# A change to a kernel

A Trainium2 kernel in Tile. Each change is traced through the code before it is run; then its result is given, and at the end why.

## The inputs

The reference program's inputs, by name, type and shape:

~~~text
x: float32 [64, 128, 256]
ctx_768: float32 [64, 128, 192]
L0_xattn_w_q: float32 [256, 1024]
L0_xattn_w_k: float32 [192, 1024]
L0_xattn_w_v: float32 [192, 1024]
L0_xattn_w_o: float32 [1024, 256]
L0_xattn_b_o: float32 [256]
L0_ffn_gate: float32 [256, 8]
L0_ffn_W1: float32 [8, 256, 512]
L0_ffn_b1: float32 [8, 512]
L0_ffn_W2: float32 [8, 512, 256]
L0_ffn_b2: float32 [8, 256]
~~~

## The kernel

This version passes the check below.

~~~python
from contextlib import ExitStack
import concourse.bass as bass
import concourse.tile as tile
from concourse import mybir
from concourse.bass import ts
from concourse.masks import make_identity
from concourse._compat import with_exitstack
F32 = mybir.dt.float32
FR = mybir.dt.float32r
BF = mybir.dt.bfloat16
I32 = mybir.dt.int32
AF = mybir.ActivationFunctionType
ALU = mybir.AluOpType
AX = mybir.AxisListType
PSUM = bass.MemoryType.PSUM
TB = 384
@with_exitstack
def xattn_moe_kernel(
    ctx: ExitStack,
    tc: tile.TileContext,
    x: bass.AP,
    context: bass.AP,
    w_q: bass.AP,
    w_k: bass.AP,
    w_v: bass.AP,
    w_o: bass.AP,
    b_o: bass.AP,
    gate: bass.AP,
    W1: bass.AP,
    b1: bass.AP,
    W2: bass.AP,
    b2: bass.AP,
    out: bass.AP,
):
    nc = tc.nc
    P = 128
    B, S, D = x.shape
    C = context.shape[2]
    INNER = w_q.shape[1]
    DH = 64
    E, _, H = W1.shape
    G = 4
    NG = B // G
    T = G * S
    ND = D // P
    CB = C - P
    NI = INNER // P
    NH = H // P
    SCALE = DH ** -0.5
    EPS = 1e-5
    NTOK = B * S
    AHEAD = 4 * TB
    REG = NTOK - 2 * T + AHEAD
    NB = (2 * NTOK + E * (TB - 1)) // TB
    NBU = 2 * NTOK // TB + E // 2
    NBA = 7
    NT = TB // P
    assert NB % 2 == NBU % 2 and AHEAD >= 2 * T + TB
    RW = D + E + 1
    TOK = D + E
    keep = ctx.enter_context(tc.tile_pool(name="keep", bufs=1))
    slots = nc.dram_tensor("slots", (E * REG + TB, RW), F32, kind="Internal").ap()
    ident = keep.tile([P, P], F32, name="ident")
    make_identity(nc, ident)
    b1T = keep.tile([P, NH, E], F32, name="b1T")
    free = keep.tile([P, E], F32, name="free")
    for e in range(E):
        nc.gpsimd.memset(free[:, e : e + 1], float(e * REG))
    empty = keep.tile([P, NT, RW], F32, name="empty")
    nc.gpsimd.memset(empty, 0.0)
    def empties():
        emptyi = keep.tile([P, NT], I32, name="emptyi")
        nc.gpsimd.iota(emptyi, pattern=[[1, NT]], base=NTOK, channel_multiplier=NT)
        nc.vector.tensor_copy(empty[:, :, TOK], emptyi)
        nc.sync.dma_start(out=slots[E * REG :].rearrange("(p i) d -> p i d", i=NT), in_=empty)
        nc.sync.dma_start(out=out[NTOK:].rearrange("(p i) d -> p i d", i=NT), in_=empty[:, :, 0:D])
    small = ctx.enter_context(tc.tile_pool(name="small", bufs=2))
    rows = ctx.enter_context(tc.tile_pool(name="rows", bufs=1))
    order = keep.tile([P, G, E], F32, name="order")
    for e in range(E):
        nc.gpsimd.memset(order[:, :, e : e + 1], float(E - e))
    ones = keep.tile([P, P], BF, name="ones")
    nc.vector.memset(ones, 1.0)
    tri = keep.tile([P, P], BF, name="tri")
    nc.gpsimd.affine_select(
        out=tri, in_=ones, pattern=[[1, P]], compare_op=ALU.is_gt, fill=0.0, base=0, channel_multiplier=-1
    )
    toki = rows.tile([P, NG * G], I32, tag="nT", name="toki")
    nc.gpsimd.iota(toki, pattern=[[P, NG * G]], base=0, channel_multiplier=1)
    tok = keep.tile([P, NG * G], F32, name="tok")
    nc.vector.tensor_copy(tok, toki)
    half = keep.tile([P, G], F32, name="half")
    nc.gpsimd.memset(half, -0.5)
    QP = P // 4
    wg = keep.tile([P, ND, QP], F32, name="wg")
    nc.gpsimd.memset(wg, 0.0)
    def layernorm(xs, dst, name):
        mv = small.tile([P, G, 2], F32, tag="mv", name=f"mv_{name}")
        for t in range(G):
            st = small.tile([P, 6], F32, tag="st", name=f"st_{name}_{t}")
            nc.vector.bn_stats(st, xs[:, t, :])
            nc.vector.bn_aggr(mv[:, t, :], st)
        rs = small.tile([P, G], F32, tag="rs", name=f"rs_{name}")
        nc.vector.tensor_scalar(rs, mv[:, :, 1], EPS, None, ALU.add)
        nc.gpsimd.tensor_tensor(rs, rs, half, ALU.pow)
        for t in range(G):
            last = nc.vector.tensor_scalar(
                dst[:, t, 0:D], xs[:, t, :], mv[:, t, 0:1], rs[:, t : t + 1], ALU.subtract, ALU.mult
            )
        return last
    def flat(p):
        return p.rearrange("p t s -> p (t s)")
    scaled = []
    def best(g, n, score):
        m = small.tile([P, G], F32, tag="m", name=f"m{n}_{g}")
        nc.vector.tensor_reduce(m, score, AX.X, ALU.max)
        key = small.tile([P, G, E], F32, tag="key", name=f"key{n}_{g}")
        nc.vector.tensor_tensor(key, score, m.unsqueeze(2).to_broadcast([P, G, E]), ALU.is_equal)
        nc.vector.tensor_tensor(key, key, order, ALU.mult)
        km = small.tile([P, G], F32, tag="km", name=f"km{n}_{g}")
        nc.vector.tensor_reduce(km, key, AX.X, ALU.max)
        hot = small.tile([P, G, E], F32, tag=f"hot{n}", name=f"hot{n}_{g}")
        nc.vector.tensor_tensor(hot, key, km.unsqueeze(2).to_broadcast([P, G, E]), ALU.is_equal)
        return hot
    def dispatch(g, xs):
        row = rows.tile([P, G, RW], F32, tag="row", name=f"row_{g}")
        with tc.issue_after(layernorm(xs, row, f"f{g}").ins):
            nc.vector.tensor_copy(row[:, :, TOK], tok[:, ts(g, G)])
        nc.scalar.dma_start(
            out=out[g * T : (g + 1) * T].rearrange("(t p) d -> p t d", p=P), in_=xs
        )
        yield
        nT = rows.tile([P, ND, T], F32, tag="nT", name=f"nT_{g}")
        for c in range(ND):
            pt = ps_tr.tile([P, G, P], F32, tag="tr", name=f"np_{g}_{c}")
            for t in range(G):
                nc.tensor.transpose(pt[:, t, :], row[:, t, ts(c, P)], ident)
            (nc.scalar.copy if c == 0 else nc.vector.tensor_copy)(nT[:, c], flat(pt))
        yield
        pl = ps_mm.tile([P, T // 2], F32, tag="mm", name=f"pl_{g}")
        for h in range(2):
            for c in range(ND):
                nc.tensor.matmul(
                    pl[ts(2 * h + c, QP)], wg[:, c], nT[:, c, ts(h, T // 2)], start=True, stop=True
                )
        lg = nT[:, 0, 0 : T // 2]
        nc.scalar.copy(lg, pl)
        yield
        pg = ps_mm.tile([P, 2, P], F32, tag="mm", name=f"pg_{g}")
        for k in range(2):
            nc.tensor.transpose(pg[:, k], lg[:, ts(k, P)], ident)
        yield
        raw = small.tile([P, G, E], F32, tag="praw", name=f"praw_{g}")
        pgv = pg.rearrange("p k (h c e) -> p h k e c", h=2, c=ND)
        for h in range(2):
            nc.vector.tensor_reduce(raw[:, ts(h, 2)], pgv[:, h, :, 0:E], AX.X, ALU.add)
        m = small.tile([P, G], F32, tag="gm", name=f"gm_{g}")
        nc.vector.tensor_reduce(m, raw, AX.X, ALU.max)
        nc.vector.tensor_tensor(raw, raw, m.unsqueeze(2).to_broadcast([P, G, E]), ALU.subtract)
        nc.scalar.activation(raw, raw, AF.Exp)
        s = small.tile([P, G], F32, tag="gs", name=f"gs_{g}")
        nc.vector.tensor_reduce(s, raw, AX.X, ALU.add)
        nc.vector.reciprocal(s, s)
        nc.vector.tensor_tensor(raw, raw, s.unsqueeze(2).to_broadcast([P, G, E]), ALU.mult)
        hot1 = best(g, 1, raw)
        rest = small.tile([P, G, E], F32, tag="rest", name=f"rest_{g}")
        nc.vector.scalar_tensor_tensor(rest, hot1, -2.0, raw, ALU.mult, ALU.add)
        hot2 = best(g, 2, rest)
        both = small.tile([P, G + 1, E], BF, tag="both", name=f"both_{g}")
        nc.gpsimd.memset(both[:, G], 0.0)
        nc.vector.tensor_tensor(both[:, 0:G], hot1, hot2, ALU.add)
        for _ in range(2 if g == NG - 1 else 1):
            yield
        pr = ps_mm.tile([P, G + 1, E], F32, tag="mm", name=f"pr_{g}")
        nc.tensor.matmul(pr, tri, both, start=True, stop=False)
        for t in range(1, G + 1):
            last = t == G
            nc.tensor.matmul(pr[:, t:, :], ones, both[:, : G + 1 - t, :], start=False, stop=last)
        slot = small.tile([P, G, E], F32, tag="slot", name=f"slot_{g}")
        nc.vector.tensor_tensor(
            slot, pr[:, 0:G, :], free.unsqueeze(1).to_broadcast([P, G, E]), ALU.add
        )
        nc.vector.tensor_tensor(free, pr[:, G, :], free, ALU.add)
        nc.vector.tensor_tensor(raw, raw, both[:, 0:G], ALU.mult)
        nc.vector.tensor_reduce(s, raw, AX.X, ALU.add)
        nc.vector.tensor_scalar(s, s, 1e-12, None, ALU.max)
        nc.vector.reciprocal(s, s)
        nc.vector.tensor_tensor(
            row[:, :, D : D + E], raw, s.unsqueeze(2).to_broadcast([P, G, E]), ALU.mult
        )
        yield
        sel = small.tile([P, 2, G], F32, tag="sel", name=f"sel_{g}")
        for n, hot in ((0, hot1), (1, hot2)):
            nc.vector.tensor_tensor(hot, hot, slot, ALU.mult)
            nc.vector.tensor_reduce(sel[:, n, :], hot, AX.X, ALU.add)
        idx = small.tile([P, 2, G], I32, tag="idx", name=f"idx_{g}")
        nc.vector.tensor_copy(idx, sel)
        for k in range(2 * G):
            if k in (2, 5) or g == NG - 1:
                yield
            t, n = divmod(k, 2)
            with tc.issue_after(scaled[-1]):
                d = nc.gpsimd.indirect_dma_start(
                    out=slots,
                    out_offset=bass.IndirectOffsetOnAxis(ap=idx[:, n, t : t + 1], axis=0),
                    in_=row[:, t, :],
                    in_offset=None,
                )
            tc.add_to_no_dep_group("dispatch", d.ins)
            tc.declare_no_dep(d.ins, group="dispatch", reason="each token and choice has its own slot")
            if g >= NG - 2:
                tc.add_to_no_dep_group("last", d.ins)
    ps_mm = ctx.enter_context(tc.tile_pool(name="ps_mm", bufs=4, space=PSUM))
    ps_tr = ctx.enter_context(tc.tile_pool(name="ps_tr", bufs=2, space=PSUM))
    NK = -(-NTOK // TB)
    def numbered(meta, pattern, base, name):
        i = meta.tile([P] + [n for _, n in pattern], I32, tag="numbers", name=f"{name}i")
        nc.gpsimd.iota(i, pattern=pattern, base=base, channel_multiplier=0)
        f = meta.tile([P] + [n for _, n in pattern], F32, name=name)
        nc.vector.tensor_copy(f, i)
        return f
    def schedule(meta, n, count, begin, name):
        cum = meta.tile([P, E + 1], F32, name=f"cum{name}")
        nc.vector.memset(cum[:, 0:1], 0.0)
        nc.vector.tensor_copy(cum[:, 1:], count)
        for e in range(1, E):
            nc.vector.tensor_tensor(cum[:, e + 1 : e + 2], cum[:, e + 1 : e + 2], cum[:, e : e + 1], ALU.add)
        blk = numbered(meta, [[1, n], [0, E + 1]], 0, f"blk{name}")
        ge = meta.tile([P, n, E + 1], F32, name=f"ge{name}")
        nc.vector.tensor_tensor(ge, blk, cum.unsqueeze(1).to_broadcast([P, n, E + 1]), ALU.is_ge)
        hot = meta.tile([P, n, E], F32, name=f"hot{name}")
        nc.vector.tensor_tensor(hot, ge[:, :, 0:E], ge[:, :, 1:], ALU.subtract)
        shift = meta.tile([P, E], F32, name=f"shift{name}")
        nc.vector.scalar_tensor_tensor(shift, cum[:, 0:E], -float(TB), begin, ALU.mult, ALU.add)
        first = meta.tile([P, n, E], F32, name=f"first{name}")
        nc.vector.scalar_tensor_tensor(
            first, blk[:, :, 0:E], float(TB), shift.unsqueeze(1).to_broadcast([P, n, E]), ALU.mult, ALU.add
        )
        nc.vector.tensor_tensor(first, first, hot, ALU.mult)
        nos = meta.tile([P, 2, n], F32, name=f"nos{name}")
        nc.vector.tensor_reduce(nos[:, 0, :], first, AX.X, ALU.add)
        nc.vector.scalar_tensor_tensor(
            nos[:, 0, :], ge[:, :, E], float(E * REG), nos[:, 0, :], ALU.mult, ALU.add
        )
        nc.vector.tensor_reduce(nos[:, 1, :], ge[:, :, 1:E], AX.X, ALU.add)
        nosi = meta.tile([P, 2, n], I32, name=f"nosi{name}")
        nc.vector.tensor_copy(nosi, nos)
        return hot, nosi
    def multiples(meta, base, op, name):
        lim = numbered(meta, [[REG, E], [TB, NK]], base, f"lim{name}")
        nc.vector.tensor_tensor(lim, lim, free.unsqueeze(2).to_broadcast([P, E, NK]), op)
        count = meta.tile([P, E], F32, name=f"count{name}")
        nc.vector.tensor_reduce(count, lim, AX.X, ALU.add)
        return count
    plan = {}
    def prefill():
        freei = keep.tile([P, E], I32, name="freei")
        nc.vector.tensor_copy(freei, free)
        for e in range(E):
            r = nc.sync.value_load(freei[0:1, e : e + 1], min_val=e * REG, max_val=e * REG + NTOK - 2 * T)
            d = nc.sync.dma_start(
                out=slots[bass.ds(r, AHEAD), :].rearrange("(n p i) d -> p n (i d)", i=NT, p=P),
                in_=empty.rearrange("p i d -> p (i d)").unsqueeze(1).to_broadcast([P, AHEAD // TB, NT * RW]),
            )
            tc.add_to_no_dep_group("fill", d.ins)
            tc.declare_no_dep(d.ins, group="fill", reason="each expert has its own region")
    def rest(meta):
        done = meta.tile([P, E], F32, name="done")
        nc.vector.tensor_reduce(done, plan["A"][0].rearrange("p n e -> p e n"), AX.X, ALU.add)
        count = multiples(meta, 0, ALU.is_lt, "B")
        total = meta.tile([P, 1], F32, name="total")
        nc.vector.tensor_reduce(total, count, AX.X, ALU.add)
        plan["used"] = meta.tile([P, 1], I32, name="used")
        nc.vector.tensor_copy(plan["used"], total)
        nc.vector.tensor_tensor(count, count, done, ALU.subtract)
        begin = meta.tile([P, E], F32, name="begin")
        nc.vector.scalar_tensor_tensor(begin, done, float(TB), plan["start"], ALU.mult, ALU.add)
        plan["B"] = schedule(meta, NB - NBA, count, begin, "B")
    def of(b, what):
        hot, nosi = plan["A" if b < NBA else "B"]
        return (hot if what == "hot" else nosi), (b if b < NBA else b - NBA)
    behind = []
    def numbers(b):
        nosi, k = of(b, "nosi")
        r = nc.sync.value_load(nosi[0:1, 0, k : k + 1], min_val=0, max_val=E * REG)
        e = nc.sync.value_load(nosi[0:1, 1, k : k + 1], min_val=0, max_val=E - 1)
        return r, e
    def fetch(b):
        with tc.issue_after(behind[-1]) if behind else ExitStack():
            r, e = numbers(b)
        w1 = wpool.tile([P, ND, H], F32, tag="w1", name=f"w1_{b}")
        nc.sync.dma_start(
            out=w1,
            in_=W1[bass.ds(e, 1)].rearrange("o (c p) h -> p (o c) h", p=P),
        )
        xb = bpool.tile([P, NT, RW], F32, tag="xb", name=f"xb_{b}")
        d = nc.sync.dma_start(out=xb, in_=slots[bass.ds(r, TB), :].rearrange("(p i) d -> p i d", i=NT))
        if b < NBA:
            tc.declare_no_dep(d.ins, group="last", reason="full blocks end before the last groups' slots")
        behind.append(d.ins)
        return xb, w1, e
    def fetch_second(b, e):
        w2 = wpool.tile([P, NH, D], F32, tag="w2", name=f"w2_{b}")
        nc.sync.dma_start(
            out=w2,
            in_=W2[bass.ds(e, 1)].rearrange("o (c p) d -> p (o c) d", p=P),
        )
        bb = wpool.tile([P, D], F32, tag="bb", name=f"bb_{b}", bufs=3)
        nc.sync.dma_start(out=bb, in_=b2[bass.ds(e, 1)].rearrange("o d -> (o d)").partition_broadcast(P))
        return w2, bb
    def split(hi, lo, src):
        nc.scalar.copy(hi, src)
        nc.vector.tensor_tensor(lo, src, hi.bitcast(F32), ALU.subtract)
    def prepare_first(b, xb, w1):
        x_hi = bpool.tile([P, ND, TB], FR, tag="x_hi", name=f"bx_hi_{b}")
        x_lo = bpool.tile([P, ND, TB], FR, tag="x_lo", name=f"bx_lo_{b}")
        w_hi = wpool.tile([P, ND, H], FR, tag="w1_hi", name=f"w1_hi_{b}")
        w_lo = wpool.tile([P, ND, H], FR, tag="w1_lo", name=f"w1_lo_{b}")
        bias = bpool.tile([P, NH], F32, tag="bias", name=f"bias_{b}")
        gt = bpool.tile([P, NT], F32, tag="gt", bufs=4, name=f"gt_{b}")
        tk = bpool.tile([P, NT], I32, tag="tk", bufs=4, name=f"tk_{b}")
        def parts():
            for c in range(ND):
                pt = ps_tr.tile([P, TB], F32, tag="tr", name=f"bxp_{b}_{c}")
                for t in range(NT):
                    nc.tensor.transpose(pt[:, ts(t, P)], xb[:, t, ts(c, P)], ident)
                split(x_hi[:, c], x_lo[:, c], pt)
                split(w_hi[:, c], w_lo[:, c], w1[:, c])
                if c == 0:
                    hot, k = of(b, "hot")
                    bs = bpool.tile([P, NH, E], F32, tag="bs", name=f"bs_{b}")
                    nc.vector.tensor_tensor(
                        bs, b1T, hot[:, k].unsqueeze(1).to_broadcast([P, NH, E]), ALU.mult
                    )
                    nc.vector.tensor_reduce(bias, bs, AX.X, ALU.add)
                if c == 1:
                    hot, k = of(b, "hot")
                    gs = bpool.tile([P, NT, E], F32, tag="gs", name=f"gs_{b}")
                    nc.vector.tensor_tensor(
                        gs, xb[:, :, D : D + E], hot[:, k].unsqueeze(1).to_broadcast([P, NT, E]), ALU.mult
                    )
                    nc.vector.tensor_reduce(gt, gs, AX.X, ALU.add)
                    nc.vector.tensor_copy(tk, xb[:, :, TOK])
                yield
        return (x_hi, x_lo, w_hi, w_lo, bias), (gt, tk), parts()
    def prepare_second(b, w2):
        w_hi = wpool.tile([P, NH, D], FR, tag="w2_hi", name=f"w2_hi_{b}")
        w_lo = wpool.tile([P, NH, D], FR, tag="w2_lo", name=f"w2_lo_{b}")
        def parts():
            for c in range(ND):
                half = ts(c, NH // ND)
                split(w_hi[:, half], w_lo[:, half], w2[:, half])
                yield
        return (w_hi, w_lo), parts()
    def first_layer(b, n, x_hi, x_lo, w_hi, w_lo, bias):
        ph = ps_mm.tile([P, TB], F32, tag="mm", name=f"ph_{b}_{n}")
        for c in range(ND):
            terms = [(w_hi, x_hi), (w_hi, x_lo), (w_lo, x_hi)]
            for k, (w, a) in enumerate(terms):
                nc.tensor.matmul(
                    ph, w[:, c, ts(n, P)], a[:, c], start=(c + k == 0), stop=(c == ND - 1 and k == 2)
                )
        h = hp.tile([P, TB], F32, tag="h", name=f"h_{b}_{n}")
        nc.scalar.activation(h, ph, AF.Relu, bias=bias[:, n : n + 1])
        h_hi = hp.tile([P, TB], FR, tag=f"h_hi{n}", name=f"h_hi_{b}_{n}")
        nc.scalar.activation(h_hi, ph, AF.Relu, bias=bias[:, n : n + 1])
        h_lo = hp.tile([P, TB], FR, tag=f"h_lo{n}", name=f"h_lo_{b}_{n}")
        nc.vector.tensor_tensor(h_lo, h, h_hi.bitcast(F32), ALU.subtract)
        return h_hi, h_lo
    def second_layer(b, t, hs, bb, w_hi, w_lo, gt, tk):
        y = bpool.tile([P, D], F32, tag="y", name=f"y_{b}_{t}", bufs=3)
        pool, tag = (ps_y, "y") if t < 2 else (ps_mm, "mm")
        py = pool.tile([P, D], F32, tag=tag, name=f"py_{b}_{t}")
        for n in range(NH):
            h_hi, h_lo = hs[n]
            terms = [(h_hi, w_hi), (h_hi, w_lo), (h_lo, w_hi)]
            for k, (a, w) in enumerate(terms):
                nc.tensor.matmul(
                    py, a[:, ts(t, P)], w[:, n], start=(n + k == 0), stop=(n == NH - 1 and k == 2)
                )
        nc.vector.tensor_tensor(y, py, bb, ALU.add)
        nc.gpsimd.tensor_tensor(y, y, gt[:, t : t + 1].to_broadcast([P, D]), ALU.mult)
        d = nc.gpsimd.indirect_dma_start(
            out=out,
            out_offset=bass.IndirectOffsetOnAxis(ap=tk[:, t : t + 1], axis=0),
            in_=y,
            in_offset=None,
            compute_op=ALU.add,
        )
        tc.add_to_no_dep_group(f"combine{b}", d.ins)
        tc.declare_no_dep(d.ins, group=f"combine{b}", reason="an expert has a token once")
    def experts(begin, end):
        behind.clear()
        got = {b: fetch(b) for b in range(begin, begin + 2)}
        w2, bb = fetch_second(begin, got[begin][2])
        first, gated, parts = prepare_first(begin, *got[begin][:2])
        yield
        for _ in parts:
            yield
        pend = None
        for b in range(begin, end):
            got.pop(b)
            if b + 2 < end:
                got[b + 2] = fetch(b + 2)
            second, parts2 = prepare_second(b, w2)
            if b + 1 < end:
                following, gated2, parts = prepare_first(b + 1, *got[b + 1][:2])
            hs = []
            for n in range(NH):
                hs.append(first_layer(b, n, *first))
                next(parts if n < ND else parts2, None)
                if pend is not None and n > 0:
                    second_layer(pend[0], n - 1, *pend[1:])
                yield
            pend = (b, hs, bb) + second + gated
            if b + 1 < end:
                w2, bb = fetch_second(b + 1, got[b + 1][2])
            first, gated = following, gated2
        for t in range(NT):
            second_layer(pend[0], t, *pend[1:])
    with ExitStack() as ctx1:
        const = ctx1.enter_context(tc.tile_pool(name="const", bufs=1))
        xpool = ctx1.enter_context(tc.tile_pool(name="xpool", bufs=2))
        one = ctx1.enter_context(tc.tile_pool(name="one", bufs=1))
        two = ctx1.enter_context(tc.tile_pool(name="two", bufs=2))
        early = ctx1.enter_context(ExitStack())
        inputs = early.enter_context(tc.tile_pool(name="inputs", bufs=1, side="right"))
        inputs2 = early.enter_context(tc.tile_pool(name="inputs2", bufs=2, side="right"))
        ps_sc = early.enter_context(tc.tile_pool(name="ps_sc", bufs=1, space=PSUM))
        def load_x(g):
            xs = xpool.tile([P, G, D], F32, tag="x", name=f"x_{g}")
            nc.sync.dma_start(out=xs, in_=x[g * G : (g + 1) * G].rearrange("b p d -> p b d"))
            return xs
        def load_context(g):
            cs = inputs.tile([P, G, 2 * P], F32, tag="ctx", name=f"ctx_{g}")
            src = context[g * G : (g + 1) * G].rearrange("b p d -> p b d")
            nc.sync.dma_start(out=cs[:, :, 0:C], in_=src)
            nc.sync.dma_start(out=cs[:, :, C : C + CB], in_=src[:, :, P:C])
            return cs
        def halves(dst_hi, dst_lo, src, scale=1.0):
            nc.scalar.mul(dst_hi, src, scale)
            nc.vector.scalar_tensor_tensor(dst_lo, src, scale, dst_hi.bitcast(F32), ALU.mult, ALU.subtract)
        def weights(n, parts, scale=1.0):
            hi = inputs.tile([P, 2, INNER], FR, name=f"w{n}_hi")
            lo = inputs.tile([P, 2, INNER], FR, name=f"w{n}_lo")
            def columns():
                for k in range(2):
                    cols = ts(k, INNER // 2)
                    raw = two.tile([P, 2, INNER // 2], F32, tag="at", bufs=3, name=f"w{n}_{k}")
                    for r, c, src in parts:
                        nc.sync.dma_start(out=raw[r, c], in_=src[:, cols])
                    yield
                    halves(hi[:, :, cols], lo[:, :, cols], raw, scale)
                    yield
            return (hi, lo), columns()
        def query_weights():
            return weights("q", [(slice(0, P), c, w_q[ts(c, P)]) for c in range(ND)], SCALE)
        def context_weights(n, w):
            lower, upper = slice(0, CB), slice(CB, P)
            return weights(n, [(slice(0, P), 0, w[0:P]), (lower, 1, w[P:C]), (upper, 1, w[P:C])])
        def output_weights():
            hi = const.tile([P, NI, D], FR, name="wo_hi")
            lo = const.tile([P, NI, D], FR, name="wo_lo")
            wov = w_o.rearrange("(c p) n -> p c n", p=P)
            for c in range(2):
                raw = two.tile([P, NI // 2, D], F32, tag="at", bufs=3, name=f"wo_{c}")
                nc.sync.dma_start(out=raw, in_=wov[:, ts(c, NI // 2)])
                halves(hi[:, ts(c, NI // 2)], lo[:, ts(c, NI // 2)], raw)
            return hi, lo
        def first_bias():
            b1r = const.tile([E * NH, P], F32, name="b1r")
            nc.sync.dma_start(out=b1r, in_=b1.rearrange("e (c p) -> (e c) p", p=P))
            b1p = ps_mm.tile([P, E, NH], F32, tag="mm", name="b1p")
            nc.tensor.transpose(b1p.rearrange("p e n -> p (e n)"), b1r, ident[: E * NH, : E * NH])
            nc.vector.tensor_copy(b1T, b1p.rearrange("p e n -> p n e"))
        keys = []
        for n in range(2):
            pair = []
            for s_ in ("hi", "lo"):
                k = inputs.tile([P, G, 2, S], FR, name=f"k_{s_}{n}")
                nc.gpsimd.memset(k.bitcast(F32), 0.0)
                pair.append(k)
            keys.append(pair)
        turned = []
        def context_side(g):
            cs = cin.pop(g)
            pt = ps_tr.tile([P, G, P], F32, tag="tr", name=f"cap_{g}")
            for t in range(G):
                nc.tensor.transpose(pt[:, t, :], cs[:, t, 0:P], ident)
            a_hi = inputs2.tile([P, T], FR, tag="ca_hi", name=f"ca_hi_{g}")
            nc.scalar.copy(a_hi, flat(pt))
            a_lo = inputs2.tile([P, T], FR, tag="ca_lo", name=f"ca_lo_{g}")
            nc.vector.tensor_tensor(a_lo, flat(pt), a_hi.bitcast(F32), ALU.subtract)
            pt = ps_tr.tile([P, G, P], F32, tag="tr", name=f"cbp_{g}")
            for t in range(G):
                nc.tensor.transpose(pt[:, t, :], cs[:, t, P : 2 * P], ident)
            b = inputs2.tile([P, T], FR, tag="cb", name=f"cb_{g}")
            turned.append(nc.scalar.copy(b, flat(pt)).ins)
            nc.vector.tensor_tensor(b[CB:P], flat(pt)[CB:P], b.bitcast(F32)[CB:P], ALU.subtract)
            return a_hi, a_lo, b
        def normalised(g):
            xn = inputs.tile([P, G, D], F32, tag="xn", name=f"xn_{g}")
            layernorm(xin[g], xn, f"a{g}")
            return xn
        def add_bias(g):
            with tc.issue_after(scaled[-1]):
                nc.gpsimd.tensor_tensor(xin[g], xin[g], bo.unsqueeze(1).to_broadcast([P, G, D]), ALU.add)
        def query_side(g, xn):
            hi = inputs.tile([P, ND, T], FR, tag="x_hi", name=f"x_hi_{g}")
            lo = inputs.tile([P, ND, T], FR, tag="x_lo", name=f"x_lo_{g}")
            def parts():
                for c in range(ND):
                    pt = ps_tr.tile([P, G, P], F32, tag="tr", name=f"xp_{g}_{c}")
                    for t in range(G):
                        nc.tensor.transpose(pt[:, t, :], xn[:, t, ts(c, P)], ident)
                    turned.append(nc.scalar.copy(hi[:, c], flat(pt)).ins)
                    nc.vector.tensor_tensor(lo[:, c], flat(pt), hi[:, c].bitcast(F32), ALU.subtract)
                    yield
            return (hi, lo), parts()
        def context_terms(c, w, cols_c, cols_w):
            a_hi, a_lo, b = c
            hi, lo = w
            return [
                (a_hi[:, cols_c], hi[:, 0, cols_w]),
                (a_lo[:, cols_c], hi[:, 0, cols_w]),
                (a_hi[:, cols_c], lo[:, 0, cols_w]),
                (b[:, cols_c], hi[:, 1, cols_w]),
                (b[0:CB, cols_c], lo[0:CB, 1, cols_w]),
            ]
        def values(g, n, t, c):
            u = n * G + t
            v = one.tile([P, 512], F32, tag=f"v{n}{t}", name=f"v_{g}_{n}_{t}")
            pv = ps_mm.tile([P, 512], F32, tag="mm", name=f"pv_{g}_{u}")
            terms = context_terms(c, wv, ts(t, P), ts(n, 512))
            for k, (a, w) in enumerate(terms):
                nc.tensor.matmul(pv, a, w, start=(k == 0), stop=(k == len(terms) - 1))
            if t % 2 == 0:
                nc.vector.tensor_copy(v, pv)
            else:
                nc.scalar.copy(v, pv)
            vs[n, t] = v
        def project_queries(g, i, xT):
            hi, lo = xT
            pq = ps_mm.tile([P, T], F32, tag="mm", name=f"pq_{g}_{i}")
            terms = []
            for k in range(ND):
                terms += [
                    (wq_hi[:, k, ts(i, P)], hi[:, k]),
                    (wq_hi[:, k, ts(i, P)], lo[:, k]),
                    (wq_lo[:, k, ts(i, P)], hi[:, k]),
                ]
            for k, (w, a) in enumerate(terms):
                nc.tensor.matmul(pq, w, a, start=(k == 0), stop=(k == len(terms) - 1))
            q_hi = inputs2.tile([P, T], FR, tag="q_hi", name=f"q_hi_{g}_{i}")
            nc.scalar.copy(q_hi, pq)
            q_lo = inputs2.tile([P, T], FR, tag="q_lo", name=f"q_lo_{g}_{i}")
            nc.vector.tensor_tensor(q_lo, pq, q_hi.bitcast(F32), ALU.subtract)
            return q_hi, q_lo
        def project_keys(g, i, c):
            pk = ps_mm.tile([P, T], F32, tag="mm", name=f"pk_{g}_{i}")
            terms = context_terms(c, wk, slice(0, T), ts(i, P))
            for k, (a, w) in enumerate(terms):
                nc.tensor.matmul(pk, w, a, start=(k == 0), stop=(k == len(terms) - 1))
            k_hi, k_lo = keys[i % 2]
            pkt = pk.rearrange("p (t k) -> p t k", k=S)
            for h in range(2):
                r = ts(h, DH)
                nc.scalar.copy(k_hi[r, :, h, :], pkt[r])
            for h in range(2):
                r = ts(h, DH)
                nc.vector.tensor_tensor(k_lo[r, :, h, :], pkt[r], k_hi.bitcast(F32)[r, :, h, :], ALU.subtract)
            return k_hi, k_lo
        def projections(g, i):
            return project_queries(g, i, xT[g]) + project_keys(g, i, cT[g])
        def scores(g, i, q_hi, q_lo, k_hi, k_lo):
            sc = ps_sc.tile([P, G, 2, S], F32, tag="sc", name=f"sc_{g}_{i}")
            for t in range(G):
                terms = [(q_hi, k_hi), (q_hi, k_lo), (q_lo, k_hi)]
                for n, (q, k) in enumerate(terms):
                    nc.tensor.matmul(
                        sc[:, t].rearrange("p h k -> p (h k)"),
                        q[:, ts(t, P)],
                        k[:, t].rearrange("p h k -> p (h k)"),
                        start=(n == 0),
                        stop=(n == 2),
                    )
            scf = sc.rearrange("p t h k -> p (t h) k")
            mx = small.tile([P, 2 * G], F32, tag="mx", name=f"mx_{g}_{i}")
            nc.vector.tensor_reduce(mx, scf, AX.X, ALU.max, negate=True)
            return scf, mx
        def weights_of(g, i, scf, mx):
            at = two.tile([P, 2 * G, S], F32, tag="at", bufs=3, name=f"at_{g}_{i}")
            with tc.issue_after(turned[-1]):
                for k in range(2 * G):
                    nc.scalar.activation(at[:, k, :], scf[:, k, :], AF.Exp, bias=mx[:, k : k + 1])
            sm = small.tile([P, 2 * G], F32, tag="sm", name=f"sm_{g}_{i}")
            nc.vector.tensor_reduce(sm, at, AX.X, ALU.add)
            rc = small.tile([P, 2 * G], F32, tag="rc", name=f"rc_{g}_{i}")
            nc.vector.reciprocal(rc, sm)
            d = nc.gpsimd.tensor_tensor(at, at, rc.unsqueeze(2).to_broadcast([P, 2 * G, S]), ALU.mult)
            scaled.append(d.ins)
            return at
        def turn(g, i, at):
            aT = []
            for h in range(2):
                pt = ps_tr.tile([P, G, S], F32, tag="tr", name=f"atp_{g}_{i}_{h}")
                for t in range(G):
                    nc.tensor.transpose(pt[:, t, :], at[:, 2 * t + h, :], ident)
                a = two.tile([P, G, S], F32, tag="aT", name=f"aT_{g}_{i}_{h}")
                turned.append(nc.scalar.copy(a, pt).ins)
                aT.append(a)
            return aT
        def mix(g, i, aT):
            col = i * P % 512
            po = ps_mm.tile([P, T], F32, tag="mm", name=f"av_{g}_{i}")
            for t in range(G):
                for h in range(2):
                    nc.tensor.matmul(
                        po[ts(h, DH), ts(t, P)],
                        vs[i * P // 512, t][:, col + h * DH : col + (h + 1) * DH],
                        aT[h][:, t, :],
                        start=True,
                        stop=True,
                    )
            hi = one.tile([P, T], FR, tag=f"o_hi{i}", name=f"o_hi_{g}_{i}")
            nc.scalar.copy(hi, po)
            lo = one.tile([P, T], FR, tag=f"o_lo{i}", name=f"o_lo_{g}_{i}")
            nc.vector.tensor_tensor(lo, po, hi.bitcast(F32), ALU.subtract)
            return hi, lo
        outputs = {}
        def project(g, t, oT):
            po, first = outputs.pop((g, t), (None, 0))
            if po is None:
                po = ps_mm.tile([P, D], F32, tag="mm", name=f"po_{g}_{t}")
            for i in range(first, len(oT)):
                hi, lo = oT[i]
                terms = [(hi, wo_hi), (hi, wo_lo), (lo, wo_hi)]
                for k, (a, w) in enumerate(terms):
                    nc.tensor.matmul(
                        po, a[:, ts(t, P)], w[:, i], start=(i + k == 0), stop=(i == NI - 1 and k == 2)
                    )
            if len(oT) == NI:
                nc.vector.tensor_tensor(xin[g][:, t, :], po, xin[g][:, t, :], ALU.add)
            else:
                outputs[g, t] = po, len(oT)
        NJ = NG * NI
        cT, xT, vs, qk, at = {}, {}, {}, {}, {}
        wk, wk_parts = context_weights("k", w_k)
        wv, wv_parts = context_weights("v", w_v)
        (wq_hi, wq_lo), wq_parts = query_weights()
        with tc.manual_schedule():
            cin = {0: load_context(0)}
            next(wk_parts)
            next(wv_parts)
            xin = {0: load_x(0)}
            next(wq_parts)
            cT[0] = context_side(0)
            next(wk_parts)
            next(wv_parts)
            xn = normalised(0)
            ks = [project_keys(0, i, cT[0]) for i in range(2)]
            next(wq_parts)
            for t in range(G):
                values(0, 0, t, cT[0])
            xT[0], parts = query_side(0, xn)
            for _ in parts:
                pass
            for i in range(2):
                qk[i] = project_queries(0, i, xT[0]) + ks[i]
            bo = const.tile([P, D], F32, name="bo")
            nc.sync.dma_start(out=bo, in_=b_o.partition_broadcast(P))
        for parts in (wk_parts, wq_parts, wv_parts):
            for _ in parts:
                pass
        for i in range(2):
            at[i] = weights_of(0, i, *scores(0, i, *qk.pop(i)))
        add_bias(0)
        qk[2] = projections(0, 2)
        wo_hi, wo_lo = output_weights()
        first_bias()
        nc.sync.dma_start(out=wg[:, :, 0:E], in_=gate.rearrange("(c p) e -> p c e", p=P))
        empties()
        oT = []
        routing = None
        for j in range(NJ):
            g, i = divmod(j, NI)
            more = g + 1 < NG
            if j + 3 < NJ:
                g2, i2 = divmod(j + 3, NI)
                qk[j + 3] = projections(g2, i2)
            if not more and i == 6:
                project(g, 1, oT)
            aT = turn(g, i, at.pop(j))
            if not more and i >= 5:
                project(g, 0, oT)
            if j + 2 < NJ:
                sc = scores(*divmod(j + 2, NI), *qk.pop(j + 2))
            if i == 2 and routing is not None:
                next(routing)
            if i == 4 and more:
                xT[g + 1], parts = query_side(g + 1, xn)
                for _ in parts:
                    pass
            if i < G:
                values(g, 1, i, cT[g])
            elif more:
                values(g + 1, 0, i - G, cT[g + 1])
            if i in (1, 5) and routing is not None:
                next(routing)
            if i == 2 and more:
                cT[g + 1] = context_side(g + 1)
            if j + 2 < NJ:
                at[j + 2] = weights_of(*divmod(j + 2, NI), *sc)
            oT.append(mix(g, i, aT))
            if more:
                if i == 0:
                    cin[g + 1] = load_context(g + 1)
                    xin[g + 1] = load_x(g + 1)
                elif i == 3:
                    add_bias(g + 1)
            if not more and i == 0:
                prefill()
                plan["start"] = numbered(keep, [[REG, E]], 0, "start")
                plan["A"] = schedule(keep, NBA, multiples(keep, TB, ALU.is_le, "A"), plan["start"], "A")
            if i not in (1, 4) and routing is not None:
                next(routing, None)
            if i == 1 and more:
                xn = normalised(g + 1)
            if i == NI - 1:
                for t in range(G):
                    project(g, t, oT)
                routing = dispatch(g, xin.pop(g))
                oT = []
            if not more and i == 5:
                early.close()
                wpool = ctx.enter_context(tc.tile_pool(name="wpool", bufs=2, side="right"))
                bpool = ctx.enter_context(tc.tile_pool(name="bpool", bufs=2, side="right"))
                hp = ctx.enter_context(tc.tile_pool(name="hp", bufs=2, side="right"))
                ps_y = ctx.enter_context(tc.tile_pool(name="ps_y", bufs=2, space=PSUM))
                work = experts(0, NBU)
                next(work)
            if not more and i > 5:
                next(work)
                next(work)
    meta = ctx.enter_context(tc.tile_pool(name="meta", bufs=1))
    for n, _ in enumerate(work):
        next(routing, None)
        if n == 8:
            rest(meta)
    used = nc.values_load(plan["used"][0:1, 0:1], min_val=0, max_val=NB)
    for b in range(NBU, NB, 2):
        with tc.If(used > b):
            for _ in experts(b, min(b + 2, NB)):
                pass
_INS = [
    "x", "ctx_768", "L0_xattn_w_q", "L0_xattn_w_k", "L0_xattn_w_v", "L0_xattn_w_o", "L0_xattn_b_o",
    "L0_ffn_gate", "L0_ffn_W1", "L0_ffn_b1", "L0_ffn_W2", "L0_ffn_b2",
]
def kernel(**inputs):
    import numpy as _np
    import concourse.bacc as _bacc
    import concourse.tile as _tile
    from concourse import mybir as _mybir
    from concourse.bass_utils import run_bass_kernel_spmd as _run
    nc = _bacc.Bacc("TRN2", target_bir_lowering=False, num_devices=1)
    arrays, args = {}, []
    for name in _INS:
        a = _np.ascontiguousarray(inputs[name])
        arrays[f"in_{name}_dram"] = a
        args.append(nc.dram_tensor(f"in_{name}_dram", a.shape, _mybir.dt.from_np(a.dtype), kind="ExternalInput").ap())
    b, s, d = inputs["x"].shape
    args.append(nc.dram_tensor("out_dram", (b * s + TB, d), _mybir.dt.float32, kind="ExternalOutput").ap())
    with _tile.TileContext(nc) as tc:
        xattn_moe_kernel(tc, *args)
    r = _run(nc, [arrays], core_ids=[0])
    return r.results[0]["out_dram"][: b * s].reshape(b, s, d)
~~~

## The check

Each version is built for the chip and then run in the instruction-level simulator with its race detector on. The run must end, and the outputs must be finite and agree with the reference within bounds. A version can fail by a data race, a semaphore race, a deadlock, NaN or inf, wrong values, a read of memory that it has not written, or a refusal by the build. The simulator fills memory that was never written with NaN and refuses most reads of bytes that still belong to an earlier tile. Tile gives a tile its slot at its first write; tiles of one tag take their slots in the order in which the code first writes them, while other ready work may be reordered; a deadlock over slots is found when the kernel is built.

## Change 1, to the kernel above

~~~diff
--- before.py
+++ after.py
@@ -473,14 +473,6 @@
             b1p = ps_mm.tile([P, E, NH], F32, tag="mm", name="b1p")
             nc.tensor.transpose(b1p.rearrange("p e n -> p (e n)"), b1r, ident[: E * NH, : E * NH])
             nc.vector.tensor_copy(b1T, b1p.rearrange("p e n -> p n e"))
-        keys = []
-        for n in range(2):
-            pair = []
-            for s_ in ("hi", "lo"):
-                k = inputs.tile([P, G, 2, S], FR, name=f"k_{s_}{n}")
-                nc.gpsimd.memset(k.bitcast(F32), 0.0)
-                pair.append(k)
-            keys.append(pair)
         turned = []
         def context_side(g):
             cs = cin.pop(g)
@@ -551,61 +543,70 @@
                 ]
             for k, (w, a) in enumerate(terms):
                 nc.tensor.matmul(pq, w, a, start=(k == 0), stop=(k == len(terms) - 1))
-            q_hi = inputs2.tile([P, T], FR, tag="q_hi", name=f"q_hi_{g}_{i}")
-            nc.scalar.copy(q_hi, pq)
-            q_lo = inputs2.tile([P, T], FR, tag="q_lo", name=f"q_lo_{g}_{i}")
-            nc.vector.tensor_tensor(q_lo, pq, q_hi.bitcast(F32), ALU.subtract)
-            return q_hi, q_lo
+            q = inputs2.tile([P, 2, T], FR, tag="q", bufs=QB, name=f"q_{g}_{i}")
+            nc.scalar.copy(q[:, 0], pq)
+            nc.vector.tensor_tensor(q[:, 1], pq, q.bitcast(F32)[:, 0], ALU.subtract)
+            return q
         def project_keys(g, i, c):
             pk = ps_mm.tile([P, T], F32, tag="mm", name=f"pk_{g}_{i}")
             terms = context_terms(c, wk, slice(0, T), ts(i, P))
             for k, (a, w) in enumerate(terms):
                 nc.tensor.matmul(pk, w, a, start=(k == 0), stop=(k == len(terms) - 1))
-            k_hi, k_lo = keys[i % 2]
             pkt = pk.rearrange("p (t k) -> p t k", k=S)
+            k = inputs2.tile([P, G, 2, S], FR, tag="k", bufs=QB, name=f"k_{g}_{i}")
+            nc.scalar.copy(k[:, :, 0], pkt)
+            nc.vector.tensor_tensor(k[:, :, 1], pkt, k.bitcast(F32)[:, :, 0], ALU.subtract)
+            return k
+        def stacked(g, i, q, k):
+            ks, qs = [], []
             for h in range(2):
-                r = ts(h, DH)
-                nc.scalar.copy(k_hi[r, :, h, :], pkt[r])
+                ks.append(inputs2.tile([P, G, 2, S], FR, tag=f"ks{h}", bufs=SB, name=f"ks_{g}_{i}_{h}"))
+                qs.append(inputs2.tile([P, T], FR, tag=f"qs{h}", bufs=SB, name=f"qs_{g}_{i}_{h}"))
             for h in range(2):
-                r = ts(h, DH)
-                nc.vector.tensor_tensor(k_lo[r, :, h, :], pkt[r], k_hi.bitcast(F32)[r, :, h, :], ALU.subtract)
-            return k_hi, k_lo
+                for u in range(2):
+                    nc.sync.dma_start(out=ks[h].bitcast(F32)[ts(u, DH)], in_=k.bitcast(F32)[ts(h, DH)])
+                for u in range(2):
+                    nc.sync.dma_start(out=qs[h].bitcast(F32)[ts(u, DH)], in_=q.bitcast(F32)[ts(h, DH), u])
+            return qs, ks
         def projections(g, i):
-            return project_queries(g, i, xT[g]) + project_keys(g, i, cT[g])
-        def scores(g, i, q_hi, q_lo, k_hi, k_lo):
-            sc = ps_sc.tile([P, G, 2, S], F32, tag="sc", name=f"sc_{g}_{i}")
+            k = project_keys(g, i, cT[g])
+            return stacked(g, i, project_queries(g, i, xT[g]), k)
+        def scores(g, i, h, qs, ks):
+            if h == 0:
+                at[g * NI + i] = two.tile([P, 2, G, S], F32, tag="at", bufs=3, name=f"at_{g}_{i}")
+                sums[g * NI + i] = small.tile([P, 2, G], F32, tag="sm", name=f"sm_{g}_{i}")
+            a = at[g * NI + i][:, h]
+            sc = ps_sc.tile([P, G, 2, S], F32, tag="sc", name=f"sc_{g}_{i}_{h}")
             for t in range(G):
-                terms = [(q_hi, k_hi), (q_hi, k_lo), (q_lo, k_hi)]
-                for n, (q, k) in enumerate(terms):
-                    nc.tensor.matmul(
-                        sc[:, t].rearrange("p h k -> p (h k)"),
-                        q[:, ts(t, P)],
-                        k[:, t].rearrange("p h k -> p (h k)"),
-                        start=(n == 0),
-                        stop=(n == 2),
-                    )
-            scf = sc.rearrange("p t h k -> p (t h) k")
-            mx = small.tile([P, 2 * G], F32, tag="mx", name=f"mx_{g}_{i}")
-            nc.vector.tensor_reduce(mx, scf, AX.X, ALU.max, negate=True)
-            return scf, mx
-        def weights_of(g, i, scf, mx):
-            at = two.tile([P, 2 * G, S], F32, tag="at", bufs=3, name=f"at_{g}_{i}")
-            with tc.issue_after(turned[-1]):
-                for k in range(2 * G):
-                    nc.scalar.activation(at[:, k, :], scf[:, k, :], AF.Exp, bias=mx[:, k : k + 1])
-            sm = small.tile([P, 2 * G], F32, tag="sm", name=f"sm_{g}_{i}")
-            nc.vector.tensor_reduce(sm, at, AX.X, ALU.add)
-            rc = small.tile([P, 2 * G], F32, tag="rc", name=f"rc_{g}_{i}")
-            nc.vector.reciprocal(rc, sm)
-            d = nc.gpsimd.tensor_tensor(at, at, rc.unsqueeze(2).to_broadcast([P, 2 * G, S]), ALU.mult)
-            scaled.append(d.ins)
-            return at
+                nc.tensor.matmul(
+                    sc[:, t].rearrange("p u k -> p (u k)"),
+                    qs[h][:, ts(t, P)],
+                    ks[h][:, t].rearrange("p u k -> p (u k)"),
+                    start=True,
+                    stop=True,
+                )
+            nc.scalar.copy(a, sc[:, :, 1])
+            nc.vector.tensor_tensor(a, sc[:, :, 0], a, ALU.add)
+            mx = small.tile([P, G], F32, tag="mx", name=f"mx_{g}_{i}_{h}")
+            nc.vector.tensor_reduce(mx, a, AX.X, ALU.max, negate=True)
+            return mx
+        def weights_of(g, i, h, mx):
+            a, sm = at[g * NI + i], sums[g * NI + i]
+            for t in range(G):
+                nc.scalar.activation(
+                    a[:, h, t], a[:, h, t], AF.Exp, bias=mx[:, t : t + 1], accum_out=sm[:, h, t : t + 1]
+                )
+            if h == 1:
+                rc = small.tile([P, 2, G], F32, tag="rc", name=f"rc_{g}_{i}")
+                nc.vector.reciprocal(rc, sm)
+                d = nc.gpsimd.tensor_tensor(a, a, rc.unsqueeze(3).to_broadcast([P, 2, G, S]), ALU.mult)
+                scaled.append(d.ins)
         def turn(g, i, at):
             aT = []
             for h in range(2):
                 pt = ps_tr.tile([P, G, S], F32, tag="tr", name=f"atp_{g}_{i}_{h}")
                 for t in range(G):
-                    nc.tensor.transpose(pt[:, t, :], at[:, 2 * t + h, :], ident)
+                    nc.tensor.transpose(pt[:, t, :], at[:, h, t], ident)
                 a = two.tile([P, G, S], F32, tag="aT", name=f"aT_{g}_{i}_{h}")
                 turned.append(nc.scalar.copy(a, pt).ins)
                 aT.append(a)
@@ -622,29 +623,30 @@
                         start=True,
                         stop=True,
                     )
-            hi = one.tile([P, T], FR, tag=f"o_hi{i}", name=f"o_hi_{g}_{i}")
+            hi = one.tile([P, T], FR, tag=f"o_hi{i % NO}", name=f"o_hi_{g}_{i}")
             nc.scalar.copy(hi, po)
-            lo = one.tile([P, T], FR, tag=f"o_lo{i}", name=f"o_lo_{g}_{i}")
+            lo = one.tile([P, T], FR, tag=f"o_lo{i % NO}", name=f"o_lo_{g}_{i}")
             nc.vector.tensor_tensor(lo, po, hi.bitcast(F32), ALU.subtract)
             return hi, lo
         outputs = {}
+        NO = NI // 2
         def project(g, t, oT):
-            po, first = outputs.pop((g, t), (None, 0))
-            if po is None:
-                po = ps_mm.tile([P, D], F32, tag="mm", name=f"po_{g}_{t}")
+            po, first = outputs.get((g, t), (None, 0))
             for i in range(first, len(oT)):
+                if i % NO == 0:
+                    po = ps_mm.tile([P, D], F32, tag="mm", name=f"po_{g}_{t}_{i}")
                 hi, lo = oT[i]
                 terms = [(hi, wo_hi), (hi, wo_lo), (lo, wo_hi)]
                 for k, (a, w) in enumerate(terms):
                     nc.tensor.matmul(
-                        po, a[:, ts(t, P)], w[:, i], start=(i + k == 0), stop=(i == NI - 1 and k == 2)
+                        po, a[:, ts(t, P)], w[:, i], start=(i % NO + k == 0), stop=(i % NO == NO - 1 and k == 2)
                     )
-            if len(oT) == NI:
-                nc.vector.tensor_tensor(xin[g][:, t, :], po, xin[g][:, t, :], ALU.add)
-            else:
-                outputs[g, t] = po, len(oT)
+                if i % NO == NO - 1:
+                    nc.vector.tensor_tensor(xin[g][:, t, :], po, xin[g][:, t, :], ALU.add)
+            outputs[g, t] = po, len(oT)
         NJ = NG * NI
-        cT, xT, vs, qk, at = {}, {}, {}, {}, {}
+        cT, xT, vs, qk, at, sums = {}, {}, {}, {}, {}, {}
+        QB, SB = 1, 2
         wk, wk_parts = context_weights("k", w_k)
         wv, wv_parts = context_weights("v", w_v)
         (wq_hi, wq_lo), wq_parts = query_weights()
@@ -666,14 +668,16 @@
             for _ in parts:
                 pass
             for i in range(2):
-                qk[i] = project_queries(0, i, xT[0]) + ks[i]
+                qk[i] = stacked(0, i, project_queries(0, i, xT[0]), ks[i])
             bo = const.tile([P, D], F32, name="bo")
             nc.sync.dma_start(out=bo, in_=b_o.partition_broadcast(P))
         for parts in (wk_parts, wq_parts, wv_parts):
             for _ in parts:
                 pass
         for i in range(2):
-            at[i] = weights_of(0, i, *scores(0, i, *qk.pop(i)))
+            qs, ks = qk.pop(i)
+            for h in range(2):
+                weights_of(0, i, h, scores(0, i, h, qs, ks))
         add_bias(0)
         qk[2] = projections(0, 2)
         wo_hi, wo_lo = output_weights()
@@ -688,13 +692,16 @@
             if j + 3 < NJ:
                 g2, i2 = divmod(j + 3, NI)
                 qk[j + 3] = projections(g2, i2)
+            if j + 2 < NJ:
+                qs, ks = qk.pop(j + 2)
+                mx = scores(*divmod(j + 2, NI), 0, qs, ks)
             if not more and i == 6:
                 project(g, 1, oT)
             aT = turn(g, i, at.pop(j))
             if not more and i >= 5:
                 project(g, 0, oT)
             if j + 2 < NJ:
-                sc = scores(*divmod(j + 2, NI), *qk.pop(j + 2))
+                weights_of(*divmod(j + 2, NI), 0, mx)
             if i == 2 and routing is not None:
                 next(routing)
             if i == 4 and more:
@@ -710,8 +717,10 @@
             if i == 2 and more:
                 cT[g + 1] = context_side(g + 1)
             if j + 2 < NJ:
-                at[j + 2] = weights_of(*divmod(j + 2, NI), *sc)
+                mx = scores(*divmod(j + 2, NI), 1, qs, ks)
             oT.append(mix(g, i, aT))
+            if j + 2 < NJ:
+                weights_of(*divmod(j + 2, NI), 1, mx)
             if more:
                 if i == 0:
                     cin[g + 1] = load_context(g + 1)
@@ -726,9 +735,10 @@
                 next(routing, None)
             if i == 1 and more:
                 xn = normalised(g + 1)
-            if i == NI - 1:
+            if i % NO == NO - 1:
                 for t in range(G):
                     project(g, t, oT)
+            if i == NI - 1:
                 routing = dispatch(g, xin.pop(g))
                 oT = []
             if not more and i == 5:
~~~

### Trace

1. Hunks in order.
- `keys` and its four zeroed `[P, G, 2, S]` tiles in `inputs` go.
- `project_queries` returns one `q` `[P, 2, T]`, tag `q`, `bufs=QB`.
- `project_keys` returns one `k` `[P, G, 2, S]`, tag `k`, `bufs=QB`.
- New `stacked` makes tags `ks0`, `ks1`, `qs0`, `qs1`, `bufs=SB`, filled by eight sync DMAs.
- `scores` runs per head, one matmul per `t`, and creates `at` and `sm`. `weights_of` uses `accum_out`; `turn` indexes `[:, h, t]`.
- `mix` uses tags `o_hi{i % NO}` and `o_lo{i % NO}`; `project` works in two halves.
- `sums`, `QB, SB = 1, 2` are added.
- The prologue inside `tc.manual_schedule()` calls `stacked(0, i, ..., ks[i])`. The loop reorders scores and weights, and projects at i = 3 and 7.

2. Sizes. S = 128, T = 512, G = 4, and INNER = 1024, since `values` is called for n = 0 and 1 at 512 columns; so NI = 8 and NO = 4. Right-side growth: `k` 4 KiB, `q` 4 KiB, `ks*` 2·2·4 = 16 KiB, `qs*` 2·2·2 = 8 KiB, total 32 KiB. Removed: 16 KiB of keys and 8 KiB of `q_hi`/`q_lo`. That is +8 KiB, against 8 fewer `o_*` tiles of 2 KiB, −16 KiB on the left. The sum falls by 8 KiB, so space is no new problem.

3. Removed zeros. Do the new keys need them? Each `ks[h]` takes partitions 0–63 and 64–127 both from `k[ts(h, DH)]`, so all 128 are written. `qs[h]` gets head h's hi half below and lo half above. One matmul gives (q_hi + q_lo)·k_hi in `u = 0` and (q_hi + q_lo)·k_lo in `u = 1`; the copy and the add join them. Nothing is read unwritten, and the sum is at least as complete as the old three terms.

4. DMA legality. Source and destination are both bitcast to F32, so no cast is requested, which the Trainium skill's DMA page would allow only from GpSimd. The partition range is dim 0 on both sides. Whether the builder demands that a float32r matmul operand come from a rounding producer is not shown; the bytes copied are already rounded.

5. PSUM. `sc` is 4 KiB, 2 banks; t = 0, 1 sit in bank 0 and t = 2, 3 in bank 1. Every matmul has `start=True, stop=True` on its own 256 columns, so a cleared bit has no later accumulation to spoil. Pools hold 4 + 2 + 2 = 8 banks. With one `sc` slot, head 1 waits until head 0's copy and add have read it; neither depends on head 1.

6. Keys in the prologue. `ks = [project_keys(0, i, cT[0]) for i in range(2)]` now makes `k_0_0` and `k_0_1`, both of tag `k`. How many slots? `QB` is 1 by the time of the call.
- `k_0_0` takes the slot at its `nc.scalar.copy(k[:, :, 0], pkt)`.
- Its last readers are the ks DMAs in `stacked(0, 0, ...)`, written after `values` and `query_side`.
- `k_0_1` is first written by the next scalar copy, in the second trip of the comprehension. It needs the slot that those later DMAs free.
Old code had a separate pair `keys[i % 2]`, so both could be held.

7. Could the order of work resolve it? Scalar engine in code order: copy to `k_0_0`, copy to `k_0_1`, the `nc.scalar.mul` of `halves` in `next(wq_parts)`, copies of odd-numbered `v`, copies of `hi[:, c]` in `query_side`, then copy to `q[:, 0]` of `q_0_0`. ScalarE's queue is strict FIFO by the Trainium skill's TensorE page. Sync queue in code order for `stacked(0, 0)`: two ks0 DMAs, two qs0 DMAs that read `q_0_0`, then two ks1 DMAs that read `k_0_0`. The cycle is:
- `k_0_1` copy waits for release of `k_0_0`;
- that release needs the ks1 DMAs;
- these sit behind the qs0 DMAs, which wait for `q_0_0`;
- `q_0_0` is written by a scalar copy behind the `k_0_1` copy.
Outside a fixed order the scheduler could take `q_0_0` first, as its tag is another one. But all of this stands under `with tc.manual_schedule():`, whose body is not printed; by its name the written order is kept. Even simple in-order slot assignment finds no free `k` slot at the `k_0_1` write.

8. The other new tags. `q_0_0` is read by `stacked(0, 0)` before `q_0_1` is written, so one slot serves. `ks*`/`qs*`: i = 0 and 1 fill both slots; `qk[2]` comes after both scores. At trip j, `projections(j+3)` needs the slot of j+1, whose scores ended in trip j−1; j+2 holds the other. Steady trips make one `k` each and stack it at once, so only the prologue holds two.

9. `at`, 3 slots. At j, `scores(j+2, 0)` writes `at[j+2]` before `turn(j)`. Live are j, j+1, j+2, and j−1 was turned in the previous trip. The `wo_0`, `wo_1` tiles still follow `at[0]`, `at[1]` and precede `at[2]`. This fits.

10. Softmax. `sm[:, h, t : t + 1]` is written by `accum_out` for all 8 pairs before `reciprocal` at h = 1. `rc.unsqueeze(3)` matches `[P, 2, G, S]`. GpSimd reads only SBUF. `turn` uses the same `[h, t]` layout.

11. `project`. i = 3: entries 0–3 start at 0, stop at 3, and are added into `xin`. `o_hi0` is rewritten by `mix` at i = 4 after those matmuls. Last group, i = 5: `project(g, 0, oT)` has first = 4 and len 5, opens a bank; i = 6 continues with 5; i = 7 finishes 6 and 7 and adds. `outputs` keeps `po` and the count under `(g, t)`, so nothing is added twice. `normalised(0)` and `normalised(g + 1)` read `xin` before its additions. The early pools close at i = 5 of the last group, after its scores for j + 2 = 127, as NG = 16; at i = 6 none remain.

12. Weighing. The arithmetic, PSUM use and later slot rotation hold. The fault met first is the single `k` slot with two key tiles written in the manually ordered prologue before the first is read. It depends on no data and would show while the kernel is built, as a slot deadlock. The remaining doubt is whether `manual_schedule` really fixes the order; if it did not, the rest would likely go through. The forecast is a deadlock.

Verdict before the run: it deadlocks (chance of passing: 14 in 100).

### Result

The version deadlocked.

~~~text
DeadlockException: Deadlock detected!
Tile both_2_4042 (needed by I-4043, InstMemset from kernel.py::170) is waiting for a slot of tag 'both' of pool 'small' (bufs=2); all of that tag's slots are held by both_0_1898, both_1_2970.
Tile k_0_1_210 (needed by I-211, InstTensorCopy from kernel.py::557) is waiting for a slot of tag 'k' of pool 'inputs2' (bufs=1); all of that tag's slots are held by k_0_0_201.
Tile pv_0_3_240 (needed by I-241, InstMatmult from kernel.py::528) is waiting for a slot of tag 'mm' of pool 'ps_mm' (bufs=4); all of that tag's slots are held by pk_0_1_204, pv_0_0_216, pv_0_1_224, pv_0_2_232.
Tile ctx_2_1487 (needed by I-1488, InstDMACopy from kernel.py::437) is waiting for a slot of tag 'ctx' of pool 'inputs' (bufs=1); all of that tag's slots are held by ctx_1_539.
Tile x_2_1490 (needed by I-1491, InstDMACopy from kernel.py::432) is waiting for a slot of tag 'x' of pool 'xpool' (bufs=2); all of that tag's slots are held by x_0_148, x_1_542.
Tile xn_1_641 (needed by I-658, InstTensorScalarPtr from kernel.py::107) is waiting for a slot of tag 'xn' of pool 'inputs' (bufs=1); all of that tag's slots are held by xn_0_174.
If the tiles on a line above must be live at the same time, raise bufs= for their tag or give some of them another tag.
  line 783, in kernel: with _tile.TileContext(nc) as tc:
~~~

## Trying a fix

Step 6 found this fault: in the message `k_0_1_210`, needed by I-211 at kernel.py line 557, waits for tag `k` of pool `inputs2` (bufs=1), held by `k_0_0_201`. The prologue must hold two key tiles, so a repair has to supply a second slot for that tag; `q` can keep one.

~~~diff
--- before.py
+++ after.py
@@ -554,5 +554,5 @@
                 nc.tensor.matmul(pk, w, a, start=(k == 0), stop=(k == len(terms) - 1))
             pkt = pk.rearrange("p (t k) -> p t k", k=S)
-            k = inputs2.tile([P, G, 2, S], FR, tag="k", bufs=QB, name=f"k_{g}_{i}")
+            k = inputs2.tile([P, G, 2, S], FR, tag="k", bufs=2, name=f"k_{g}_{i}")
             nc.scalar.copy(k[:, :, 0], pkt)
             nc.vector.tensor_tensor(k[:, :, 1], pkt, k.bitcast(F32)[:, :, 0], ALU.subtract)
~~~

With two `k` slots, `k_0_0` and `k_0_1` are both held until `stacked` reads them; each `q` tile is stacked before the next is written. The slot costs 4 KiB, against a total that had fallen by 8 KiB, so it fits. The waits on `mm`, `ctx`, `x`, `xn` and `both` likely follow from the first. What remains is a fault never reached before, such as the build's view of float32r operands filled by DMA, or the race detector. A pass is likely. Chance of passing: 82 in 100.

The patched version passed the check.

The run confirms that a second `k` slot cures the fault; the patched version was not run on a chip. It keeps the change and gives up 4 KiB of the 8 KiB saved. `QB` now sizes `q` alone. The try's "has to supply a second slot" is too strong: two key tiles are held only because the `stacked` calls come after both `project_keys` calls. The pass bears out the likely reading of the other waits, but tests no hunk alone.

## Why change 1 failed

A tile's slot comes free only after its last access, here that of its last reader. A tile that reuses the slot can be written only if that reader does not itself wait, through data or a kept order, for the new tile's write or for work behind it. Here `with tc.manual_schedule():` encloses the comprehension over `project_keys` and the later `stacked` calls. The last DMAs that read `k_0_0` stand behind those that need `q_0_0`, and the scalar copy into `q_0_0` stands behind the one into `k_0_1`. The older kernel was protected by `keys[i % 2]`, two pairs allocated once.

On a chip. The build stops while the instructions are being ordered, so no program exists and nothing reaches a chip.

The trace in hindsight. The forecast of a deadlock was right. Steps 6 and 7 decided it. Recounted for change 1: 32 KiB added and 24 KiB removed on the right, 16 KiB saved on the left, eight PSUM banks.

Step 7 rested partly on `manual_schedule`, whose body is not printed; the deadlock agrees with the written order being kept on each engine. The message shows `pv_0_0` to `pv_0_2` already holding slots, though they are written after the stuck copy into `k_0_1`, so one order over all engines was likely not kept. It did not list the full `mm` slots, likely a further effect of the stall.

The patched version keeps the bitcast DMAs into float32r tiles, which step 4 left in doubt, the three `at` slots and the halved `project`, so the check accepts those. The trace named no second fault, and the run showed none.

To carry over. When a change replaces per-index buffers by a pool tag, count the tiles of that tag that a fixed-order section makes before the first is last read. If they outnumber the slots, check whether that last reader can still run while the next tile's first write waits; a reader written before that write is the simple safe case. Prologues that make several tiles ahead are the place to look, even if the steady loop makes one at a time.
